# A change to a kernel

A Trainium2 kernel in raw Bass. Each change is traced through the code before it is run; then its result is given, and at the end why.

## The inputs

From the reference program:

~~~python
kernel_name = 'mk_adaln_d1_jaxref_r8_8ff9f5'
~~~

The reference program's inputs, by name, type and shape:

~~~text
L0_attn_x: float32 [8, 1024, 128]
L0_attn_ln1_w: float32 [128]
L0_attn_mu_r: float32 [128]
L0_attn_mu_k: float32 [128]
L0_attn_mu_v: float32 [128]
L0_attn_mu_w: float32 [128]
L0_attn_mu_g: float32 [128]
L0_attn_Wr: float32 [128, 128]
L0_attn_Wk: float32 [128, 128]
L0_attn_Wv: float32 [128, 128]
L0_attn_Wg: float32 [128, 128]
L0_attn_Wo: float32 [128, 128]
L0_attn_w0: float32 [128]
L0_attn_wA: float32 [128, 64]
L0_attn_wB: float32 [64, 128]
L0_attn_u: float32 [16, 8]
L0_attn_gn_w: float32 [16, 8]
L0_attn_gn_b: float32 [16, 8]
L0_attn_ln2_w: float32 [128]
L0_attn_ffn_w1: float32 [128, 512]
L0_attn_ffn_w2: float32 [512, 128]
L0_ffn_Wg: float32 [8, 128]
L0_ffn_W1: float32 [8, 512, 128]
L0_ffn_b1: float32 [8, 512]
L0_ffn_Wo: float32 [128, 256]
L0_ffn_bo: float32 [128]
L0_c: float32 [8, 128]
L0_wmod: float32 [128, 768]
~~~

## The kernel

This version passes the check below. Parts that the changes do not touch are left out, as marked.

~~~python
from contextlib import ExitStack
import numpy as np
import concourse.bass as bass
from concourse import mybir
F32 = mybir.dt.float32
F32R = mybir.dt.float32r
I32 = mybir.dt.int32
ALU = mybir.AluOpType
ACT = mybir.ActivationFunctionType
AX_X = mybir.AxisListType.X
P = 128
EPS_LN = 1e-5
# ... lines 13 to 18 left out
GATE, TAGS, ROW = P, 2 * P, 2 * P + TAG
PACK = 1 << 12
WHOLE = float(3 << 22)
class Signals:
    def __init__(self, nc, block, names, lists):
        self.by_name = {n: nc.alloc_semaphore(f"{block}_{n}") for n in names}
        for n, k in lists.items():
            self.by_name[n] = [nc.alloc_semaphore(f"{block}_{n}{i}") for i in range(k)]
# ... lines 27 to 32 left out
class Router:
    PEAK, FIRST, SECOND, DEN, GAIN, NEXT, TOP, CODE, FLAG, GAP = range(10)
    TWO_FOUND, CHOSEN, TAGGED, PLACED, STEPS = 7, 14, 25, 27, 30
    def __init__(self, dve, stepped, rank, codes, hits, mask, sel, pos, tot, off, carry_on, small, share):
# ... lines 37 to 41 left out
        self.rank = rank.unsqueeze(1).broadcast_to([P, self.groups, self.experts])
        self.codes = codes.unsqueeze(1).broadcast_to([P, self.groups, self.classes])
# ... lines 44 to 49 left out
    def row(self, i):
        return self.small[:, i, :]
    def wide(self, i, width):
        return self.small[:, i, :].unsqueeze(2).broadcast_to([P, self.groups, width])
    def peak(self, lg):
        self.did(self.chained().tensor_reduce(self.row(self.PEAK), lg, AX_X, ALU.max))
# ... lines 56 to 59 left out
    def first_place(self):
        self.did(self.chained().tensor_reduce(self.row(self.FIRST), self.hits, AX_X, ALU.max))
# ... lines 62 to 65 left out
    def second(self):
        self.did(self.chained().tensor_reduce(self.row(self.SECOND), self.hits, AX_X, ALU.max))
# ... lines 68 to 71 left out
    def second_place(self):
        self.did(self.chained().tensor_reduce(self.row(self.NEXT), self.hits, AX_X, ALU.max))
    def top(self):
        self.did(self.chained().tensor_tensor(self.row(self.TOP), self.row(self.FIRST), self.row(self.NEXT), ALU.max))
    def bottom(self):
        self.did(self.chained().tensor_tensor(self.row(self.CODE), self.row(self.FIRST), self.row(self.NEXT), ALU.min))
    def code(self):
        self.did(self.chained().scalar_tensor_tensor(out=self.row(self.CODE), in0=self.row(self.TOP), scalar=float(self.experts),
                                                     in1=self.row(self.CODE), op0=ALU.mult, op1=ALU.add))
    def select(self):
        self.did(self.chained().tensor_tensor(self.sel, self.codes, self.wide(self.CODE, self.classes), ALU.is_equal))
    def total(self, lg):
        self.did(self.chained().tensor_reduce(self.row(self.DEN), lg, AX_X, ALU.add))
    def denominator(self):
        self.did(self.chained().scalar_tensor_tensor(out=self.row(self.DEN), in0=self.row(self.DEN), scalar=EPS_TOPK,
                                                     in1=self.row(self.GAIN), op0=ALU.mult, op1=ALU.add))
    def one_more(self):
        self.did(self.chained().tensor_scalar(self.row(self.DEN), self.row(self.DEN), 1.0, None, ALU.add))
    def first_share(self):
        self.did(self.chained().reciprocal(self.share[:, 0], self.row(self.DEN)))
    def second_share(self):
        self.did(self.chained().tensor_tensor(self.share[:, 1], self.share[:, 0], self.row(self.GAIN), ALU.mult))
    def share_sum(self, tags):
        self.did(self.chained().tensor_tensor(tags[:, :, BOTH], self.share[:, 0], self.share[:, 1], ALU.add))
    def flag(self):
        self.did(self.chained().tensor_tensor(self.row(self.FLAG), self.row(self.FIRST), self.row(self.NEXT), ALU.is_gt))
    def gap(self):
        self.did(self.chained().tensor_tensor(self.row(self.GAP), self.share[:, 0], self.share[:, 1], ALU.subtract))
    def flagged_gap(self):
        self.did(self.chained().tensor_tensor(self.row(self.GAP), self.row(self.GAP), self.row(self.FLAG), ALU.mult))
    def low_share(self, tags):
        self.did(self.chained().tensor_tensor(tags[:, :, LOW], self.share[:, 1], self.row(self.GAP), ALU.add))
    def high_share(self, tags):
        self.did(self.chained().tensor_tensor(tags[:, :, HIGH], self.share[:, 0], self.row(self.GAP), ALU.subtract))
# ... lines 106 to 112 left out
    def rows(self):
        self.did(self.chained().tensor_reduce(self.row(self.TOP), self.pos, AX_X, ALU.add))
    def whole_rows(self, dest):
        self.did(self.chained().tensor_copy(dest, self.row(self.TOP)))
# ... lines 117 to 171 left out
def after(eng, sem, tile, step=1, k=1):
# ... lines 173 to 176 left out
def build(nc, ins, out):
# ... lines 178 to 182 left out
    E, H2, _ = ins["L0_ffn_W1"].shape
    HE = H2 // 2
    NT = 512
    NQ = NT // P
    TPB = T // NT
    TILES = B * TPB
    RG = 4 * NQ
    CLASSES, STRIDE = E * (E - 1) // 2, TILES * NT + P
# ... lines 191 to 195 left out
    b1_dram = nc.dram_tensor("b1_scratch", (2, E * H2), F32, kind="Internal").ap()
    EARLY = TILES - 4
    pay_dram = nc.dram_tensor("tokens_scratch", (EARLY * NT, D), F32, kind="Internal").ap()
    sorted_dram = nc.dram_tensor("sorted_scratch", (CLASSES * STRIDE + P, ROW), F32, kind="Internal").ap()
    out_rows = out.rearrange("b t d -> (b t) d")
    early_groups = (EARLY * NT - (CLASSES - 1) * P) // P // 2 * 2
    late_groups = TILES * NT // P + CLASSES - 1 - early_groups
    assert 0 < early_groups <= P and late_groups <= P
    with ExitStack() as keep:
        ident = keep.enter_context(nc.sbuf_tensor("ident", [P, P], F32))
        with nc.sbuf_tensor("h_all", [P, TILES, NQ, P], F32) as h_all:
            pass
        w_hi, w_lo = (keep.enter_context(nc.sbuf_tensor(n, [P, E, H2], F32R)) for n in ("w_hi", "w_lo"))
        assert 2 * E * H2 <= TILES * NT and H2 == NT
        logits = keep.enter_context(nc.sbuf_tensor("logits", [P, TILES * NQ, E], F32))
        expert_rank = keep.enter_context(nc.sbuf_tensor("expert_rank", [P, E], F32))
        out_w = keep.enter_context(nc.sbuf_tensor("out_w", [P, NH2, P], F32))
        tags = keep.enter_context(nc.sbuf_tensor("tags", [P, EARLY * NQ - RG, TAG], F32))
        state_rows = keep.enter_context(nc.sbuf_tensor("state_rows", [P, max(DK * (1 + T), 2 * RG * ROW)], F32))
        last_rows = state_rows[:, 0:2 * RG * ROW].rearrange("p (g c) -> p g c", c=ROW)
        end_table = keep.enter_context(nc.sbuf_tensor("end_table", [1, CLASSES], I32))
        dest = keep.enter_context(nc.sbuf_tensor("dest", [P, TILES * NQ], I32))
        below, ones = (keep.enter_context(nc.sbuf_tensor(n, [P, P], F32)) for n in ("below", "ones"))
        starts, codes, pair_steps = (keep.enter_context(nc.sbuf_tensor(n, [P, CLASSES], F32)) for n in ("starts", "codes", "pair_steps"))
        column = keep.enter_context(nc.sbuf_tensor("column", [P, 1], F32))
        row_table, pair_table = (keep.enter_context(nc.sbuf_tensor(n, [1, early_groups + late_groups], I32)) for n in ("row_table", "pair_table"))
        work, done = keep.enter_context(nc.sbuf_tensor("work", [P, 8, CLASSES], F32)), keep.enter_context(nc.sbuf_tensor("done", [P, 1 + CLASSES], F32))
        at = keep.enter_context(nc.sbuf_tensor("at", [P, 4], F32))
        hits, mask = (keep.enter_context(nc.sbuf_tensor(n, [P, RG, E], F32)) for n in ("hits", "mask"))
        sel, pos = (keep.enter_context(nc.sbuf_tensor(n, [P, RG, CLASSES], F32)) for n in ("sel", "pos"))
        tot, off, carry_on = (keep.enter_context(nc.sbuf_tensor(n, [P, CLASSES, 1 + RG], F32)) for n in ("tot", "off", "carry_on"))
        small, share = keep.enter_context(nc.sbuf_tensor("small", [P, 10, RG], F32)), keep.enter_context(nc.sbuf_tensor("share", [P, 2, RG], F32))
        with nc.sbuf_tensor("rs_prod", [P, 2, 4, NT], F32) as rs_prod:
            pass
        bias_all = keep.enter_context(nc.sbuf_tensor("bias_all", [P, E * H2], F32R))
        assert E * H2 == 8 * NT
        kept = (w_hi, w_lo, out_w, logits, expert_rank, tags, state_rows, last_rows, end_table, dest, below, ones, starts, codes, pair_steps, column, row_table, pair_table,
                work, done, at, hits, mask, sel, pos, tot, off, carry_on, small, share, rs_prod, bias_all, early_groups, late_groups, EARLY)
        signals = attention_block(nc, ins, x_rows, mods_dram, pay_dram, sorted_dram, out_rows, b1_dram, ident, h_all, kept,
                                  B, D, H, DK, LORA, NF, E, NT, NQ, TPB, TILES)
        signals.reset(nc)
        expert_block(nc, ins, out_rows, sorted_dram, ident, kept,
                     B, D, E, HE, NH2, NT, NQ, TPB, TILES)
def attention_block(nc, ins, x_rows, mods_dram, pay_dram, sorted_dram, out_rows, b1_dram, ident, h_all, kept,
                    B, D, H, DK, LORA, NF, E, NT, NQ, TPB, TILES):
# ... lines 241 to 245 left out
    (w_hi, w_lo, out_w, logits, expert_rank, tags, state_rows, last_rows, end_table, dest, below, ones, starts, codes, pair_steps, column, row_table, pair_table,
     work, done, at, hits, mask, sel, pos, tot, off, carry_on, small, share, rs_prod, bias_all, early_groups, late_groups, early) = kept
    NH2 = out_w.shape[1]
    RG = hits.shape[1]
    CLASSES, STRIDE = sel.shape[2], TILES * NT + P
    H2 = w_hi.shape[2]
# ... lines 252 to 257 left out
    MIX_R, MIX_K, MIX_V, MIX_W, MIX_G = (row - ROW_MUR for row in (ROW_MUR, ROW_MUK, ROW_MUV, ROW_MUW, ROW_MUG))
# ... lines 259 to 264 left out
    with ExitStack() as ctx:
        def sb(name, shape, dt=F32):
            return ctx.enter_context(nc.sbuf_tensor(name, shape, dt))
        def bank(name):
            return ctx.enter_context(nc.psum_tensor(name, [P, 512], F32))
# ... lines 270 to 276 left out
        gate_w = sb("gate_w", [P, E])
        gate_rows = sb("gate_rows", [E, P])
# ... lines 279 to 293 left out
        b1_raw, b1_hi, b1_lo = (h_all[0:E, i].rearrange("e q d -> e (q d)") for i in range(B1_TILE, B1_TILE + 3))
# ... lines 295 to 333 left out
        assert E <= len(w_full)
        s = Signals(nc, "attention", (
            "vectors_in weights_in more_in cond_in ident_zero ident_ready wpad_zero consts_ready route_consts "
            "cols_ps cols_ready selectors_part gate_ps gate_ready silu_ready cT_ps cT_ready "
            "mod_ps mod_copied mod_step mod_ready mod_stored first_mods_ps first_mods_ready setup_step weights_step mix_ready "
            "ln1_stats ln1_mv ln1_ve ln1_rstd xn1_ready h_scaled h_ready ssq1_ready rms1_ve rms1_rstd hn_ready "
            "hnT_ps hnT_ready hnlo_ready k_ps v_ps vT_ready "
            "lora_ps lora_ready w_ps expw_ready d_ready r_ps r_ready "
            "g_ps silu_set ruk_ready bonus_ps bonus_ready red_even red_odd "
            "o_ready cen_ps osq_ready var_ready sd_ready rsg_ready onorm_ready onT_ps wo_ready ogated_ready wo_ps x1_ready "
            "ssq3_ready rms2_ve rms2_rstd h2_ready h2T_ps h2T_ready h2lo_ready ffn2_ps y_ready y_gated x2_ready "
            "shift1_ready shift2_ready scan_ready rs_ready kv_ready ln2_stats ln2_mv ln2_ve ln2_rstd xn4_ready h3_scaled h3_ready h3T_ps h3T_ready logits_ps logits_ready "
            "small_ps small_ready expert_in expert_ps expert_hi expert_lo b1_ready b1_stored bias_in route_step exps_ready ranks_ps totals_ps totals_ready unlisted_ready blank_stored last_staged gates_in gates_spread last_listed tags_set out_w_in listed table_step table_ps").split(),
            {"early_in": 2, "late_in": 2, "x_loaded": 2, "xre_loaded": 2, "x2_stored": 2, "h3_stored": 2, "staged": 2, "listed": 2, "v_spread": SPREADS,
             "ffn1_ps": NF, "gelu_ready": NF})
        MAX_LAG = 11
        CONSTS, ROUTE_CONSTS = 6 + DK, 36
        BIAS_AT, CLEAR_AT = 5, 1
        TABLE_AT = early + ROUTE_LAG
        WEIGHTS_AT, FIRST_PRODUCT_AT, GATE_AT, FIRST_KEY_AT = 2, 1, 5, 1
        ROWS_AT, EXPERTS_AT = TILES + 5, TILES + 4
        GATES_AT = ROWS_AT + 1
        CH = NT // P
        VECTOR_EXPERTS = E
        def beside(t, tile, work, *args):
            if isinstance(t, int) and t == tile:
                work(*args)
        def run_pipeline(step, before):
            for it in range(TILES + MAX_LAG):
                if it in before:
                    before[it]()
                step(lambda lag: [(it - lag, (it - lag) % 2, (it - lag) // TPB)] if 0 <= it - lag <= LAST else [],
                     lambda lag: [((it - ROUTE_LAG - lag) // BATCH) for _ in range(1)
                                  if (it - ROUTE_LAG - lag) % BATCH == 0 and 0 <= (it - ROUTE_LAG - lag) // BATCH < BATCHES])
        def quarters(ap):
            return ap.rearrange("p (q d) -> p q d", q=NQ)
        def mod_row(which, batch):
            row = mods_early[:, batch % 2, which, :] if which < GA else mods_late[:, batch % 2, which - GA, :]
            return row.unsqueeze(1).broadcast_to([P, NQ, P])
# ... lines 373 to 379 stand in the diff
                sp.dma_start(xin[p][:], x_rows[t]).then_inc(s["x_loaded"][p], 16)
            def load_early(b):
                sp.dma_start(mods_early[:, b % 2], mods_dram[b, SA:GA, :].unsqueeze(0).broadcast_to([P, 2, P])).then_inc(s["early_in"][b % 2], 16)
            def load_late(b):
                sp.dma_start(mods_late[:, b % 2], mods_dram[b, GA:GB, :].unsqueeze(0).broadcast_to([P, 3, P])).then_inc(s["late_in"][b % 2], 16)
            sp.dma_start(c_rows, ins["L0_c"]).then_inc(s["cond_in"], 16)
            sp.dma_start(staged[:, 0:6, :].rearrange("p a d -> p (a d)"), ins["L0_wmod"]).then_inc(s["cond_in"], 16)
            for row, name in ((ROW_LN1, "ln1_w"), (ROW_MUR, "mu_r"), (ROW_MUK, "mu_k"), (ROW_MUV, "mu_v"),
                              (ROW_MUW, "mu_w"), (ROW_MUG, "mu_g"), (ROW_W0, "w0"), (ROW_LN2, "ln2_w")):
                sp.dma_start(rows[row:row + 1, :], ins["L0_attn_" + name].rearrange("(a d) -> a d", a=1)) \
                    .then_inc(s["vectors_in"], 16)
            sp.dma_start(rows[ROW_U:ROW_U + 1, :].rearrange("a (h k) -> a h k", h=H),
                         ins["L0_attn_u"].rearrange("(a h) k -> a h k", a=1)).then_inc(s["vectors_in"], 16)
            for i, name in enumerate(("gn_w", "gn_b")):
                sp.dma_start(gn_rows[i:i + 1, :].rearrange("a (h j) -> a h j", h=H),
                             ins["L0_attn_" + name].rearrange("(a h) j -> a h j", a=1)).then_inc(s["vectors_in"], 16)
            for tile in range(2):
                load_tokens(tile, tile)
            sp.wait_ge(s["wpad_zero"], 2)
            sp.dma_start(wa[:, 0:LORA], ins["L0_attn_wA"]).then_inc(s["weights_in"], 16)
            sp.wait_ge(s["mod_ps"], 2)
            for i, name in enumerate(("Wk", "Wv", "Wr", "Wg")):
                sp.dma_start(staged[:, i, :], ins["L0_attn_" + name]).then_inc(s["weights_in"], 16)
            sp.wait_ge(s["mod_ready"], 1)
            sp.dma_start(mods_dram, mod_rows).then_inc(s["mod_stored"], 16)
            sp.dma_start(w1_full, ins["L0_attn_ffn_w1"]).then_inc(s["weights_in"], 16)
            sp.dma_start(wb[0:LORA, :], ins["L0_attn_wB"]).then_inc(s["weights_in"], 16)
            sp.wait_ge(s["mod_stored"], 16)
            load_early(1)
            load_late(1)
            for j in range(DK):
                sp.dma_start(wo[j * H:(j + 1) * H, :],
                             ins["L0_attn_Wo"].rearrange("(h j) d -> j h d", j=DK)[j]).then_inc(s["more_in"], 16)
            sp.dma_start(w2[:], ins["L0_attn_ffn_w2"].rearrange("(c p) d -> p c d", p=P)).then_inc(s["more_in"], 16)
            sp.dma_start(gate_rows[:], ins["L0_ffn_Wg"]).then_inc(s["more_in"], 16)
            sp.dma_start(b1_raw, ins["L0_ffn_b1"]).then_inc(s["more_in"], 16)
            def store_blank():
                sp.wait_ge(s["unlisted_ready"], 2)
                sp.dma_start(sorted_dram[CLASSES * STRIDE:], unlisted[:, 0:ROW]).then_inc(s["blank_stored"], 16)
            def store_bias():
                sp.wait_ge(s["b1_ready"], 2)
                for i, half in enumerate((b1_hi, b1_lo)):
                    sp.dma_start(b1_dram[i].rearrange("(e h) -> e h", e=E), half.bitcast(F32)).then_inc(s["b1_stored"], 16)
            def spread_bias():
                sp.wait_ge(s["b1_stored"], 32)
                sp.wait_ge(s["expert_ps"], E)
                for i in range(2):
                    sp.dma_start(bias_all[i:i + 1, :].bitcast(F32), b1_dram[i:i + 1, :]).then_inc(s["bias_in"], 16)
            def spread_value(idx, t, p):
                after(sp, s["vT_ready"], t)
                if idx < SPREADS:
                    after(sp, s["kv_ready"], t - 1, DK, idx + SPREADS + 1)
                else:
                    after(sp, s["kv_ready"], t, DK, idx - SPREADS + 1)
                j = ORDER[idx]
                sp.dma_start(v_spread[idx % SPREADS][:], vT[p][j * H:(j + 1) * H, :].unsqueeze(1).broadcast_to([H, DK, NT])) \
                    .then_inc(s["v_spread"][idx % SPREADS], 16)
            def step(tile, batch):
                for t, p, b in tile(0):
                    if t >= 2:
                        after(sp, s["xn1_ready"], t - 2)
                        load_tokens(t, p)
                for t, p, b in tile(2):
                    if p == 1 and b + 2 < B:
                        after(sp, s["h_ready"], t)
                        load_early(b + 2)
                for t, p, b in tile(8):
                    if p == 0 and 0 < b < B - 1:
                        after(sp, s["h3_ready"], t - 1)
                        after(sp, s["y_gated"], t - 1)
                        load_late(b + 1)
                for t, p, b in tile(3):
                    spread_value(2, t, p)
                    spread_value(3, t, p)
                    spread_value(4, t, p)
                    spread_value(5, t, p)
                for t, p, b in tile(8):
                    after(sp, s["h3_ready"], t)
                    if not isinstance(t, int) or t < early:
                        sp.dma_start(pay_tiles[t], h3[p][:]).then_inc(s["h3_stored"][p], 16)
                    else:
                        sp.wait_ge(s["rs_ready"], TILES * DK)
                        sp.dma_start(last_rows[:, (t - early) * NQ + RG:(t - early + 1) * NQ + RG, 0:P], h3[p][:]).then_inc(s["h3_stored"][p], 16)
                for t, p, b in tile(7):
                    after(sp, s["x2_ready"], t)
                    sp.dma_start(out_tiles[t], x2[p][:]).then_inc(s["x2_stored"][p], 16)
                for t, p, b in tile(3):
                    spread_value(6, t, p)
# ... lines 468 to 492 left out
            def stage_pair(r, m):
                if r < LISTED - 1:
                    first, k = r * RG + 2 * m, m % 2
# ... lines 496 to 500 left out
                    sp.dma_start(stage[k][:, :, 0:P], pay_groups[:, first:first + 2, :]).then_inc(s["staged"][k], 16)
                    sp.dma_start(stage[k][:, :, GATE:TAGS], mods_dram[first * P // (TPB * NT), GB:GB + 1, :].unsqueeze(0).broadcast_to([P, 2, P])) \
                        .then_inc(s["staged"][k], 16)
                    sp.dma_start(stage[k][:, :, TAGS:], tags[:, first:first + 2, :]).then_inc(s["staged"][k], 16)
            def load_last_rows():
# ... lines 506 to 509 left out
                for i in range(2 * BATCH // TPB):
                    first = i * TPB * NQ
                    sp.dma_start(last_rows[:, first, GATE:TAGS], mods_dram[early // TPB - BATCH // TPB + i, GB:GB + 1, :].broadcast_to([P, P])).then_inc(s["gates_in"], 16)
# ... lines 513 to 519 left out
            sp.wait_ge(s["bias_in"], 32)
            sp.wait_ge(s["blank_stored"], 16)
        @block.gpsimd
        def _(pool):
# ... lines 524 to 538 left out
            for e in range(E):
                pool.memset(expert_rank[:, e:e + 1], float(E - e)).then_inc(s["route_consts"], 1)
            pool.memset(ones[:], 1.0).then_inc(s["route_consts"], 1)
            pool.memset(carry_on[:], 1.0).then_inc(s["route_consts"], 1)
            for i in range(E - 1):
                first, end = i * (2 * E - i - 1) // 2, (i + 1) * (2 * E - i - 2) // 2
                pool.iota(codes[:, first:end], [[-1, end - first]], base=E * (E - i) + E - i - 1, channel_multiplier=0, allow_small_or_imprecise_dtypes=True) \
                    .then_inc(s["route_consts"], 1)
                if first < end - 1:
                    pool.memset(pair_steps[:, first:end - 1], float(H2 * PACK)).then_inc(s["route_consts"], 1)
                pool.memset(pair_steps[:, end - 1:end], float(H2 + (i + 3 - E) * H2 * PACK if i < E - 2 else 0)).then_inc(s["route_consts"], 1)
# ... lines 550 to 555 left out
            pool.iota(starts[:], [[STRIDE, CLASSES]], base=0, channel_multiplier=0, allow_small_or_imprecise_dtypes=True).then_inc(s["route_consts"], 1)
# ... lines 557 to 560 left out
            def list_pair(r, m):
# ... lines 562 to 565 left out
                for n in range(2 * m, 2 * m + 2):
                    g = r * RG + n
                    if r < LISTED - 1:
                        pool.indirect_dma_start(sorted_dram, bass.IndirectOffsetOnAxis(ap=dest[:, g:g + 1], axis=0), stage[k][:, n % 2, :], None).then_inc(s["listed"][k], 16)
                    else:
                        pool.indirect_dma_start(sorted_dram, bass.IndirectOffsetOnAxis(ap=dest[:, g:g + 1], axis=0), last_rows[:, n, :], None).then_inc(s["last_listed"], 16)
# ... lines 572 to 711 left out
        @block.scalar
        def _(act):
# ... lines 714 to 728 left out
            def keep_gate():
                act.wait_ge(s["gate_ps"], 1)
                act.activation(gate_w[:], ps_m[:, 0:E], ACT.Copy).then_inc(s["gate_ready"], 1)
# ... lines 732 to 735 left out
            def normalize(dst, src, scale, shift, done):
                for q in range(NQ):
                    ins_ = act.activation(dst[:, q, :], src[:, q, :], ACT.Identity, scale=scale[:, q:q + 1], bias=shift[:, q:q + 1])
# ... lines 739 to 743 left out
            def step(tile, batch):
# ... lines 745 to 748 left out
                for t, p, b in tile(8):
                    after(act, s["logits_ps"], t)
                    act.activation(logits[:, t * NQ:(t + 1) * NQ, :].rearrange("p q e -> p (q e)"), ps_m[:, 0:NQ * E], ACT.Copy) \
# ... lines 752 to 760 left out
                for r in batch(1):
# ... lines 762 to 764 left out
                    act.activation(tot[:, :, 1:1 + RG], ps_m[:, 0:RG * CLASSES].rearrange("p (g e) -> p e g", e=CLASSES), ACT.Copy) \
# ... lines 766 to 810 left out
                for t, p, b in tile(3):
                    after(act, s["var_ready"], t)
                    act.activation(sd_g[:], var_g[:], ACT.Sqrt, scale=1.0 / DK, bias=eps_gn[:]).then_inc(s["sd_ready"], 1)
# ... lines 814 to 822 left out
                for t, p, b in tile(1):
                    after(act, s["w_ps"], t)
                    act.activation(exp_w[:], ps_f[0][:], ACT.Exp, bias=cols[:, ROW_W0:ROW_W0 + 1]).then_inc(s["expw_ready"], 1)
# ... lines 826 to 830 left out
                for t, p, b in tile(7):
# ... lines 832 to 834 left out
                    beside(t, LAST, round_experts, 7, E)
# ... lines 836 to 841 left out
            def load_experts():
# ... lines 843 to 846 left out
                for e in range(E):
                    act.dma_start(rs_prod[:, e // 4, e % 4].rearrange("p (c d) -> p c d", d=P), w_dram[e]).then_inc(s["expert_in"], 16)
            def spread_gates():
                act.wait_ge(s["gates_in"], 16 * 2 * BATCH // TPB)
                for i in range(2 * BATCH // TPB):
                    first = i * TPB * NQ
                    ins_ = act.activation(last_rows[:, first + 1:first + TPB * NQ, GATE:TAGS],
                                          last_rows[:, first:first + 1, GATE:TAGS].broadcast_to([P, TPB * NQ - 1, P]), ACT.Copy)
                ins_.then_inc(s["gates_spread"], 1)
            def round_experts(first, end):
                act.wait_ge(s["y_ready"], TILES)
                for e in range(first, end):
                    act.wait_ge(s["expert_ps"], e + 1)
                    act.activation(w_full[e][:], split_banks[e % SPLIT_BANKS][:], ACT.Copy)
                    act.activation(w_hi[:, e], split_banks[e % SPLIT_BANKS][:], ACT.Copy).then_inc(s["expert_hi"], 1)
# ... lines 862 to 870 left out
        @block.tensor
        def _(pe):
# ... lines 873 to 890 left out
            def await_weights():
# ... lines 892 to 895 left out
                pe.transpose(ps_m[:, 0:E], gate_rows[:], ident[0:E, 0:E]).then_inc(s["gate_ps"], 1)
# ... lines 897 to 922 left out
            def step(tile, batch):
# ... lines 924 to 940 left out
                for t, p, b in tile(8):
# ... lines 942 to 947 left out
                    beside(t, LAST - 1, turn_experts, SPLIT_BANKS, E)
# ... lines 949 to 968 left out
                for t, p, b in tile(8):
                    after(pe, s["h3T_ready"], t)
                    for q in range(NQ):
                        mm = pe.matmul(ps_m[:, q * E:(q + 1) * E], h3T[:, q * P:(q + 1) * P], gate_w[:], start=True, stop=True)
# ... lines 973 to 978 left out
                for r in batch(1):
                    pe.wait_ge(s["logits_ready"], min((r + 1) * BATCH + 1, TILES))
                    pe.wait_ge(s["route_step"], r * Router.STEPS + Router.CHOSEN)
                    pe.matmul(ps_m[:, 0:RG * CLASSES], ones[:], sel[:].rearrange("p g e -> p (g e)"), start=True, stop=True).then_inc(s["totals_ps"], 1)
# ... lines 983 to 1027 left out
                for r in batch(1):
                    pe.wait_ge(s["totals_ready"], r + 1)
                    after(pe, s["gelu_ready"][3], min(r * BATCH + ROUTE_LAG - 4, LAST))
                    pe.matmul(ps_m[:, 0:RG * CLASSES], below[:], sel[:].rearrange("p g e -> p (g e)"), start=True, stop=True).then_inc(s["ranks_ps"], 1)
# ... lines 1032 to 1037 left out
            def turn_experts(first, end):
                pe.wait_ge(s["expert_in"], 16 * E)
                for e in range(first, end):
# ... lines 1041 to 1053 left out
        @block.vector
        def _(dve):
# ... lines 1056 to 1064 left out
            dve.tensor_copy(bonus_w[:].rearrange("p (j h) -> p j h", h=H), head_of_key[:].unsqueeze(1).broadcast_to([P, DK, H]))
            dve.scalar_tensor_tensor(out=center_w[:].rearrange("p (j h) -> p j h", h=H),
                                     in0=head_of_val[:].unsqueeze(1).broadcast_to([P, DK, H]), scalar=-1.0 / DK,
# ... lines 1068 to 1120 left out
            def scan(idx, p):
                first = 0.0 if p == 0 else state[idx][:, NT:NT + 1]
                dve.tensor_tensor_scan(state[idx][:, 1 + p * NT:1 + (p + 1) * NT], decay[:], kv[idx % 2][:], first, ALU.mult, ALU.add) \
                    .then_inc(s["scan_ready"], 1)
            def step(tile, batch):
# ... lines 1126 to 1146 left out
                for r in batch(3):
                    dve.wait_ge(s["ranks_ps"], r + 1)
                    router.positions(ps_m[:, 0:RG * CLASSES].rearrange("p (g e) -> p g e", e=CLASSES))
# ... lines 1150 to 1182 left out
                for t, p, b in tile(5):
                    after(dve, s["rsg_ready"], t)
                    dve.tensor_tensor(o_norm[:].rearrange("p (q j h) -> p q j h", q=NQ, h=H),
                                      ps_k1[:].rearrange("p (q j h) -> p q j h", q=NQ, h=H),
                                      rs_g[:].unsqueeze(2).broadcast_to([P, NQ, DK, H]), ALU.mult).then_inc(s["onorm_ready"], 1)
# ... lines 1188 to 1331 left out
            def early_table():
                dve.wait_ge(s["route_step"], LISTED * Router.STEPS)
                table = Table(dve, s["table_step"], 0, off[:], starts[:], pair_steps[:], ones[:, 0:CLASSES], column[:], work[:], done[:], at[:, 0:2], STRIDE)
# ... lines 1335 to 1342 left out
            def late_table():
                dve.wait_ge(s["route_step"], BATCHES * Router.STEPS)
                table = Table(dve, s["table_step"], Table.EARLY_STEPS, off[:], starts[:], pair_steps[:], ones[:, 0:CLASSES], column[:], work[:], done[:], at[:, 2:4], STRIDE)
# ... lines 1346 to 1354 left out
                p = LAST % 2
                after(dve, s["y_gated"], LAST)
                after(dve, s["xre_loaded"][p], LAST // TPB, 16, 16)
                dve.tensor_tensor(x2[p][:], h_all[:, LAST], x2[p][:], ALU.add).then_inc(s["x2_ready"], 1)
            def gate_last():
                dve.wait_ge(s["y_ready"], TILES)
                await_row(dve, s["late_in"], LAST // TPB)
                dve.tensor_tensor(h_all[:, LAST], h_all[:, LAST], mod_row(GA, LAST // TPB), ALU.mult).then_inc(s["y_gated"], 1)
            def experts_rest():
                for e in range(VECTOR_EXPERTS):
                    dve.wait_ge(s["expert_hi"], e + 1)
                    dve.wait_ge(s["x2_ready"], E + e + 1)
                    dve.tensor_tensor(w_lo[:, e], w_full[e][:], w_hi[:, e].bitcast(F32), ALU.subtract).then_inc(s["expert_lo"], 1)
            run_pipeline(step, {WEIGHTS_AT: prepare_weights, BIAS_AT: split_bias, TABLE_AT: early_table})
            dve.wait_ge(s["route_step"], BATCHES * Router.STEPS)
            dve.tensor_copy(end_table[:], off[0:1, :, RG:RG + 1].rearrange("p e g -> p (e g)"))
            late_table()
            dve.wait_ge(s["table_ps"], 1)
            for first, n, of in ((0, early_groups, 0), (early_groups, late_groups, 2)):
                dve.tensor_copy(row_table[:, first:first + n], ps_m[0:1, of * P:of * P + n])
                dve.tensor_scalar(pair_table[:, first:first + n], ps_m[0:1, (of + 1) * P:(of + 1) * P + n], float(H2 * PACK), None, ALU.add)
            dve.wait_ge(s["expert_lo"], E)
    return s
def expert_block(nc, ins, out_rows, sorted_dram, ident, kept,
                 B, D, E, HE, NH2, NT, NQ, TPB, TILES):
    (w_hi, w_lo, out_w, logits, expert_rank, tags, state_rows, last_rows, end_table, dest, below, ones, starts, codes, pair_steps, column, row_table, pair_table,
     work, done, at, hits, mask, sel, pos, tot, off, carry_on, small, share, rs_prod, bias_all, early_groups, late_groups, early) = kept
    H2 = 2 * HE
    RG = hits.shape[1]
    CLASSES, STRIDE = sel.shape[2], TILES * NT + P
    GROUPS = early_groups + late_groups
    PAIRS, EARLY_PAIRS = (GROUPS + 1) // 2, early_groups // 2
    LOADS, RESULTS = 6, 4
    LATE_BATCH, FILLS = early * NQ, 4
    with ExitStack() as ctx:
        def sb(name, shape, dt=F32):
            return ctx.enter_context(nc.sbuf_tensor(name, shape, dt))
# ... lines 1392 to 1398 stand in the diff
        half = [sb(f"half{i}", [P, HE]) for i in range(2)]
        glu = [sb(f"glu{i}", [P, 2, HE]) for i in range(2)]
        gT = [sb(f"gT{i}", [P, NH2, 2 * P]) for i in range(2)]
        res = [sb(f"res{i}", [P, 2, P]) for i in range(RESULTS)]
        ps_t = [bank(f"ps_t{i}") for i in range(2)]
        ps_a, ps_b = ([bank(f"ps_{n}{i}") for i in range(2)] for n in ("a", "b"))
        ps_n, ps_y = bank("ps_n"), bank("ps_y")
        s = Signals(nc, "experts", (
            "small_in parts_set xT_ps xT_hi_ready xT_lo_ready a_ps b_ps sig_a_ready sig_b_ready half_ready glu_a glu_b glu_ready "
            "gT_ps gT_ready y_ps biased res_ready listed filled").split(),
            {"x_in": LOADS, "stored": RESULTS})
        def members(k):
            return min(2, GROUPS - 2 * k)
        def count_to(k, ring):
            return sum(members(j) for j in range(k % ring, k + 1, ring))
        def slot(j):
            return 2 * (j // 2 % LOADS) + j % 2
        def share_of(j, which):
            return xg[:, slot(j), TAGS + which:TAGS + which + 1]
        block = ctx.enter_context(nc.Block())
        @block.sync
        def _(sp):
            def load_group(j):
                k = j // 2
                if k >= LOADS and j % 2 == 0:
                    sp.wait_ge(s["stored"][(k - LOADS) % RESULTS], 16 * count_to(k - LOADS, RESULTS))
                row = sp.value_load(row_table[0:1, j:j + 1], min_val=0, max_val=CLASSES * STRIDE)
                sp.dma_start(xg[:, slot(j), :], sorted_dram[bass.ds(row, P), :]).then_inc(s["x_in"][k % LOADS], 16)
            for j in range(2 * LOADS):
                load_group(j)
                if j == 1:
                    sp.dma_start(out_b[:], ins["L0_ffn_bo"].unsqueeze(0).broadcast_to([P, P])).then_inc(s["small_in"], 16)
            for j in range(2 * LOADS, GROUPS):
                if j == early_groups:
                    sp.wait_ge(s["listed"], 16 * RG)
                    sp.wait_ge(s["filled"], 16 * CLASSES)
                load_group(j)
        @block.tensor
        def _(pe):
            def turn(k):
                n = members(k)
                pe.wait_ge(s["x_in"][k % LOADS], 16 * count_to(k, LOADS))
                if k >= 2:
                    pe.wait_ge(s["xT_lo_ready"], k - 1)
                for i in range(n):
                    mm = pe.transpose(ps_t[k % 2][:, i * P:(i + 1) * P], xg[:, 2 * (k % LOADS) + i, 0:P], ident[:])
# ... lines 1445 to 1451 stand in the diff
                pe.matmul(dst[:], xT_lo[k % 2][:, cols_of], w_first, start=False, stop=True).then_inc(done_, 1)
            def group(k, i):
                j = 2 * k + i
                both = pe.value_load(pair_table[0:1, j:j + 1], min_val=0, max_val=(E - 1) * H2 * (PACK + 1))
                low, high = ((e).with_bounds(min_val=0, max_val=(E - 1) * H2) for e in (both & (PACK - 1), both >> 12))
                if i == 0:
                    pe.wait_ge(s["xT_hi_ready"], k + 1)
                    pe.wait_ge(s["xT_lo_ready"], k + 1)
                if j >= 2:
                    pe.wait_ge(s["glu_ready"], j - 1)
                expert(ps_a[j % 2], low, k, i, s["a_ps"])
                expert(ps_b[j % 2], high, k, i, s["b_ps"])
            def turn_glu(k):
                pe.wait_ge(s["glu_ready"], 2 * k + members(k))
                if k >= 1:
                    pe.wait_ge(s["gT_ready"], k)
                for h in range(NH2):
                    for i in range(members(k)):
                        mm = pe.transpose(ps_n[:, (2 * h + i) * P:(2 * h + i + 1) * P], glu[k % 2][:, i, h * P:(h + 1) * P], ident[:])
                mm.then_inc(s["gT_ps"], 1)
            def project(k):
                pe.wait_ge(s["gT_ready"], k + 1)
                if k >= 1:
                    pe.wait_ge(s["res_ready"], k)
                for i in range(members(k)):
# ... lines 1477 to 1483 stand in the diff
                if k + 1 < PAIRS:
                    turn(k + 1)
                if k >= 1:
                    turn_glu(k - 1)
                if members(k) == 2:
                    group(k, 1)
                if k >= 1:
                    project(k - 1)
            turn_glu(PAIRS - 1)
            project(PAIRS - 1)
        @block.scalar
        def _(act):
            def round_pair(k):
                n = members(k)
                act.wait_ge(s["xT_ps"], k + 1)
                if k >= 2:
                    act.wait_ge(s["b_ps"], 2 * (k - 1))
                act.activation(xT_hi[k % 2][:, 0:n * P], ps_t[k % 2][:, 0:n * P], ACT.Copy).then_inc(s["xT_hi_ready"], 1)
            def gates(j):
                act.wait_ge(s["a_ps"], j + 1)
                if j >= 2:
                    act.wait_ge(s["glu_ready"], j - 1)
                act.activation(sig[j % 2][:, 0], ps_a[j % 2][:, HE:H2], ACT.Sigmoid).then_inc(s["sig_a_ready"], 1)
                act.wait_ge(s["b_ps"], j + 1)
                act.activation(sig[j % 2][:, 1], ps_b[j % 2][:, HE:H2], ACT.Sigmoid).then_inc(s["sig_b_ready"], 1)
            def keep_glu(k):
                n = members(k)
                act.wait_ge(s["gT_ps"], k + 1)
                if k >= 2:
                    act.wait_ge(s["y_ps"], k - 1)
# ... lines 1514 to 1520 stand in the diff
                    fill_end(c)
                gates(2 * k)
                if k + 1 < PAIRS:
                    round_pair(k + 1)
                if k >= 1:
                    keep_glu(k - 1)
                if members(k) == 2:
                    gates(2 * k + 1)
            keep_glu(PAIRS - 1)
        @block.gpsimd
        def _(pool):
            def scatter(k, i):
                j = 2 * k + i
                pool.wait_ge(s["res_ready"], k + 1)
                pool.indirect_dma_start(out_rows, bass.IndirectOffsetOnAxis(ap=share_of(j, ID).bitcast(I32), axis=0), res[k % RESULTS][:, i, :], None,
                                        bounds_check=TILES * NT - 1, oob_is_err=False, compute_op=ALU.add).then_inc(s["stored"][k % RESULTS], 16)
            def list_late():
                for n in range(RG):
                    g = LATE_BATCH + n
                    pool.indirect_dma_start(sorted_dram, bass.IndirectOffsetOnAxis(ap=dest[:, g:g + 1], axis=0), last_rows[:, RG + n, :], None).then_inc(s["listed"], 16)
            list_late()
            for k in range(PAIRS):
                if k >= 1:
                    scatter(k - 1, 0)
                    scatter(k - 1, 1)
            for i in range(members(PAIRS - 1)):
                scatter(PAIRS - 1, i)
            for i in range(RESULTS):
                pool.wait_ge(s["stored"][i], 16 * sum(members(k) for k in range(i, PAIRS, RESULTS)))
        @block.vector
        def _(dve):
            def rest_pair(k):
                n = members(k)
                dve.wait_ge(s["xT_hi_ready"], k + 1)
                if k >= 2:
                    dve.wait_ge(s["b_ps"], 2 * (k - 1))
                dve.tensor_tensor(xT_lo[k % 2][:, 0:n * P], ps_t[k % 2][:, 0:n * P], xT_hi[k % 2][:, 0:n * P].bitcast(F32), ALU.subtract) \
                    .then_inc(s["xT_lo_ready"], 1)
            def low_half(j):
                dve.wait_ge(s["sig_a_ready"], j + 1)
                dve.scalar_tensor_tensor(out=ps_a[j % 2][:, 0:HE], in0=ps_a[j % 2][:, 0:HE], scalar=share_of(j, LOW), in1=sig[j % 2][:, 0],
                                         op0=ALU.mult, op1=ALU.mult).then_inc(s["glu_a"], 1)
            def high_half(j):
                dve.wait_ge(s["sig_b_ready"], j + 1)
                if j >= 2:
                    dve.wait_ge(s["glu_ready"], j - 1)
                dve.scalar_tensor_tensor(out=half[j % 2][:], in0=ps_b[j % 2][:, 0:HE], scalar=share_of(j, HIGH), in1=sig[j % 2][:, 1],
                                         op0=ALU.mult, op1=ALU.mult).then_inc(s["glu_b"], 1)
            def join(j):
                k = j // 2
                dve.wait_ge(s["glu_a"], j + 1)
                dve.wait_ge(s["glu_b"], j + 1)
                if k >= 2:
                    dve.wait_ge(s["gT_ps"], k - 1)
                dve.tensor_tensor(glu[k % 2][:, j % 2, :], ps_a[j % 2][:, 0:HE], half[j % 2][:], ALU.add).then_inc(s["glu_ready"], 1)
            def bias(k, i):
                j = 2 * k + i
                dve.wait_ge(s["y_ps"], k + 1)
                dve.scalar_tensor_tensor(out=ps_y[:, i * P:(i + 1) * P], in0=out_b[:], scalar=share_of(j, BOTH), in1=ps_y[:, i * P:(i + 1) * P],
                                         op0=ALU.mult, op1=ALU.add).then_inc(s["biased"], 1)
            def finish(k):
                n, first = members(k), slot(2 * k)
                dve.wait_ge(s["biased"], 2 * k + n)
                if k >= RESULTS:
# ... lines 1585 to 1592 stand in the diff
            for k in range(PAIRS):
                low_half(2 * k)
                high_half(2 * k)
                if k + 1 < PAIRS:
                    rest_pair(k + 1)
                join(2 * k)
                if members(k) == 2:
                    low_half(2 * k + 1)
                    high_half(2 * k + 1)
                    join(2 * k + 1)
                if k >= 1:
                    bias(k - 1, 0)
                if k >= 1:
                    bias(k - 1, 1)
                if k >= 1:
                    finish(k - 1)
            for i in range(members(PAIRS - 1)):
                bias(PAIRS - 1, i)
            finish(PAIRS - 1)
_INS = ["L0_attn_x", "L0_attn_ln1_w", "L0_attn_mu_r", "L0_attn_mu_k", "L0_attn_mu_v", "L0_attn_mu_w", "L0_attn_mu_g",
        "L0_attn_Wr", "L0_attn_Wk", "L0_attn_Wv", "L0_attn_Wg", "L0_attn_Wo", "L0_attn_w0", "L0_attn_wA", "L0_attn_wB",
        "L0_attn_u", "L0_attn_gn_w", "L0_attn_gn_b", "L0_attn_ln2_w", "L0_attn_ffn_w1", "L0_attn_ffn_w2",
        "L0_ffn_Wg", "L0_ffn_W1", "L0_ffn_b1", "L0_ffn_Wo", "L0_ffn_bo", "L0_c", "L0_wmod"]
def kernel(**inputs):
    import concourse.bacc as bacc
    from concourse.bass_utils import run_bass_kernel_spmd
    nc = bacc.Bacc("TRN2", target_bir_lowering=False, num_devices=1)
    arrays, args = {}, {}
    for name in _INS:
        a = np.ascontiguousarray(inputs[name])
        arrays[f"in_{name}"] = a
        args[name] = nc.dram_tensor(f"in_{name}", a.shape, mybir.dt.from_np(a.dtype), kind="ExternalInput").ap()
    shape = inputs["L0_attn_x"].shape
    out = nc.dram_tensor("out_0", shape, F32, kind="ExternalOutput").ap()
    build(nc, args, out)
    r = run_bass_kernel_spmd(nc, [arrays], core_ids=[0])
    return r.results[0]["out_0"]
~~~

## The check

Each version is built for the chip and then run in the instruction-level simulator with its race detector on. The run must end, and the outputs must be finite and agree with the reference within bounds. A version can fail by a data race, a semaphore race, a deadlock, NaN or inf, wrong values, a read of memory that it has not written, or a refusal by the build. The simulator fills memory that was never written with NaN and refuses most reads of bytes that still belong to an earlier tile.

## Change 1, to the kernel above

~~~diff
--- before.py
+++ after.py
@@ -373,7 +373,7 @@
         def await_row(eng, loaded, batch):
             if batch > 0:
                 eng.wait_ge(loaded[batch % 2], 16 * ((batch + 1) // 2))
-        block = ctx.enter_context(nc.Block())
+        block = ctx.enter_context(nc.Block(no_gpsimd_drain=True))
         @block.sync
         def _(sp):
             def load_tokens(t, p):
@@ -1392,7 +1392,7 @@
         def bank(name):
             return ctx.enter_context(nc.psum_tensor(name, [P, 512], F32))
         out_b = sb("out_b", [P, P])
-        parts_f, parts = sb("parts_f", [2, P]), sb("parts", [2, P], F32R)
+        parts_f, parts = sb("parts_f", [P, P]), sb("parts", [P, P], F32R)
         xg = sb("xg", [P, 2 * LOADS, ROW])
         xT_hi, xT_lo = ([sb(f"{n}{i}", [P, 2 * P], F32R) for i in range(2)] for n in ("xT_hi", "xT_lo"))
         sig = [sb(f"sig{i}", [P, 2, HE]) for i in range(2)]
@@ -1445,7 +1445,7 @@
                 mm.then_inc(s["xT_ps"], 1)
             def expert(dst, first, k, i, done_):
                 cols_of = slice(i * P, (i + 1) * P)
-                w_first, w_rest, bias = (w[:, bass.ds(first, H2)] for w in (w_hi[:].rearrange("p e h -> p (e h)"), w_lo[:].rearrange("p e h -> p (e h)"), bias_all[0:2]))
+                w_first, w_rest, bias = (w[:, bass.ds(first, H2)] for w in (w_hi[:].rearrange("p e h -> p (e h)"), w_lo[:].rearrange("p e h -> p (e h)"), bias_all))
                 pe.matmul(dst[:], parts[:], bias, start=True, stop=False)
                 pe.matmul(dst[:], xT_hi[k % 2][:, cols_of], w_first, start=False, stop=False)
                 pe.matmul(dst[:], xT_hi[k % 2][:, cols_of], w_rest, start=False, stop=False)
@@ -1477,7 +1477,7 @@
                     for h in range(NH2):
                         mm = pe.matmul(ps_y[:, i * P:(i + 1) * P], gT[k % 2][:, h, i * P:(i + 1) * P], out_w[:, h, :], start=(h == 0), stop=(h == NH2 - 1))
                 mm.then_inc(s["y_ps"], 1)
-            pe.wait_ge(s["parts_set"], 2)
+            pe.wait_ge(s["parts_set"], 3)
             turn(0)
             for k in range(PAIRS):
                 group(k, 0)
@@ -1514,7 +1514,8 @@
                 act.activation(gT[k % 2][:, :, 0:n * P], ps_n[:].rearrange("p (h c) -> p h c", h=NH2)[:, :, 0:n * P], ACT.Copy).then_inc(s["gT_ready"], 1)
             def fill_end(c):
                 row = act.value_load(end_table[0:1, c:c + 1], min_val=0, max_val=CLASSES * STRIDE)
-                act.dma_start(sorted_dram[bass.ds(row, P), :], sorted_dram[CLASSES * STRIDE:, :]).then_inc(s["filled"], 16)
+                act.dma_start(sorted_dram[bass.ds(row, P), :].rearrange("(a r) c -> a (r c)", a=P // 8), sorted_dram[CLASSES * STRIDE:, :].rearrange("(a r) c -> a (r c)", a=P // 8)) \
+                    .then_inc(s["filled"], 16)
             round_pair(0)
             for k in range(PAIRS):
                 for c in range(FILLS * k, min(FILLS * (k + 1), CLASSES)):
@@ -1585,8 +1586,10 @@
                     dve.wait_ge(s["stored"][k % RESULTS], 16 * count_to(k - RESULTS, RESULTS))
                 y = ps_y[:, 0:n * P].rearrange("p (i d) -> p i d", i=n)
                 dve.tensor_tensor(res[k % RESULTS][:, 0:n], y, xg[:, first:first + n, GATE:TAGS], ALU.mult).then_inc(s["res_ready"], 1)
-            dve.memset(parts_f[:], 1.0).then_inc(s["parts_set"], 1)
+            dve.memset(parts_f[:], 0.0).then_inc(s["parts_set"], 1)
             dve.wait_ge(s["parts_set"], 1)
+            dve.memset(parts_f[0:2, :], 1.0).then_inc(s["parts_set"], 1)
+            dve.wait_ge(s["parts_set"], 2)
             dve.tensor_copy(parts[:], parts_f[:]).then_inc(s["parts_set"], 1)
             dve.wait_ge(s["small_in"], 16)
             rest_pair(0)
~~~

### Trace

1. Hunks, in order.
 - The attention block becomes `nc.Block(no_gpsimd_drain=True)`. This touches the end of the first block, ahead of `signals.reset(nc)`.
 - `parts_f` and `parts` grow from [2, P] to [P, P].
 - In `expert`, the moving bias operand changes from `bias_all[0:2]` to `bias_all`, so its contraction goes from 2 to 128 partitions. The banks are `ps_a` and `ps_b`.
 - PE waits for `parts_set` at 3 instead of 2.
 - `fill_end` reshapes both DRAM sides to 16 rows of 8*ROW elements; semaphore `filled`.
 - DVE zeroes `parts_f`, waits, writes ones to rows 0:2, waits, then copies to `parts`.

2. The drain flag. Which Pool work could outlive the block? The visible Pool tail is `indirect_dma_start` from `list_pair`, incrementing `s["listed"][k]` or `s["last_listed"]`. These are asynchronous DMAs: the Trainium skill says the ordering available for them is the full completion increment on their semaphore. With the drain gone, the expert block's gathers of `sorted_dram` need those waits. Lines 513 to 519 (end of the SP stream) and 572 to 711 (rest of the Pool stream) are left out, so the waits on `last_listed` cannot be quoted.
   What about Pool compute? The printed set-up memsets and iotas increment `route_consts`, counted by `ROUTE_CONSTS`, and they feed routing. Toward its end DVE has `dve.wait_ge(s["table_ps"], 1)`, which comes after the uses of `codes`, `starts` and `pair_steps`. Nothing printed is left uncovered. A small risk stays with the unseen Pool tail and with the reset of its semaphores.

3. Space for `parts`. Per partition, [2, P] and [P, P] are both 128*4 = 512 bytes, and an allocation of fewer partitions reserves those bytes on all partitions. The growth is zero, and later addresses do not move.

4. DVE sequence. memset 0.0 brings `parts_set` to 1; `wait_ge 1`; memset of rows 0:2 to 1.0 brings it to 2; `wait_ge 2`; `tensor_copy(parts, parts_f)` brings it to 3. The overlapping write on rows 0 and 1 is ordered by the first wait, and the copy's read by the second. These increments all come from DVE in a chain, so value 3 can only mean the copy has completed. PE's `wait_ge(s["parts_set"], 3)` precedes `turn(0)` and thus the first `expert`. Had it stayed at 2 it would have passed early; it was moved. Rows 0:2 start at partition 0 and the source is SBUF, so the operands are legal. The copy's F32R output is the same kind as before.

5. Shapes of the bias matmul. Stationary `parts[:]` is [128, 128]. Moving `bias_all[:, bass.ds(first, H2)]` is [128, 512], since `H2 == NT` and NT = 512. The output `dst[:]` is [128, 512], one 2 KiB bank. `bias_all` is now indexed as a tensor handle and not a slice of one; a handle's index with a column slice gives an access pattern just as `bias_all[0:2]` did. `first` is bounded by (E-1)*H2, so its last slice ends at E*H2, the width of the tensor. `start=True` is on this matmul and the following ones have `start=False`, so accumulation in the bank begins as before.

6. Which bytes do partitions 2..127 of `bias_all` hold? Under the name `bias_all` the only printed writes are `sp.dma_start(bias_all[i:i + 1, :].bitcast(F32), ...)` for i = 0, 1. Rows 2..127 have no writer by that name. If those bytes were never written, they would be NaN.
   The allocation order matters. `rs_prod` [P, 2, 4, NT] is allocated inside a `with` that only passes, so its space is released, and `bias_all` [P, E * H2] is the next allocation. `assert E * H2 == 8 * NT` makes both 8*512*4 = 16384 bytes per partition, at the same start if the released space is reused, which is what the pair of lines is arranged for.
   `load_experts` does `act.dma_start(rs_prod[:, e // 4, e % 4].rearrange("p (c d) -> p c d", d=P), w_dram[e])`. With H2 = NT, E is 8. e = 0 fills [0,0], e = 3 fills [0,3], e = 4 fills [1,0], e = 7 fills [1,3]: all eight slots of 512 elements, on all 128 partitions. Every byte of rows 2..127 is thus written with finite input weights.

7. Is that write complete and ordered before the read? `turn_experts` has `pe.wait_ge(s["expert_in"], 16 * E)`, the full count of the eight DMAs, in the first block. SP then waits `expert_ps` at E before overwriting rows 0 and 1, and `bias_in` at 32 at the end of its stream. The reads come in the second block, after both. No printed line of the second block writes `bias_all` or `rs_prod`.

8. Does the alias itself get refused? These are raw SBUF tensors, not tiles of a pool with tracked slots, and the bytes are written memory. `h_all` is likewise used after its own `with` has closed. If the simulator tied bytes to the allocated name, rows 2..127 would be an error on the first bias matmul; this is the largest remaining doubt. The code shows no such ownership step between the two names.

9. Values of that matmul. For output row m, the sum over k of parts[k, m] * bias_all[k, n] is hi + lo from k = 0, 1, plus 126 products 0 * finite weight = 0. The weights left there were not rounded to F32R, but a zero factor removes any rounding effect. The sum equals the old result.

10. The fill DMA. `sorted_dram` has CLASSES*STRIDE + P rows, so the source slice has 128 rows of ROW contiguous elements. With a = 16, r = 8, each side becomes [16, 8*ROW], the row step 8*ROW matching contiguous rows. The destination is `bass.ds(row, P)`, also 128 whole rows, and a dynamic offset does not alter the strides. Byte r of the source goes to byte r of the destination, as before. The outer size 16 on both sides gives k = 16 engines by the Trainium skill's DMA page, and the completion is still 16. SP's `wait_ge(s["filled"], 16 * CLASSES)` matches CLASSES issues. Source and destination do not meet: fills sit in class ranges below the blank area, and the DRAM-side regrouping involves no SBUF partition rule.

11. Weighing. The riskiest new access is the read of `bias_all` rows 2..127. It is closed by the `rs_prod` DMAs of `load_experts`, the assert `E * H2 == 8 * NT` and the wait `16 * E`, giving finite bytes times zero. Second is the missing Pool drain before the reset, whose deciding lines are partly unseen. Should a failure come, the first candidate is a refused read of those rows, then a semaphore race at the reset. The forecast is that the version passes.

Verdict before the run: it passes the check (chance of passing: 68 in 100).

### Result

The version read memory that it had not written, or went out of bounds.

~~~text
RuntimeError: Attempt to read data for sbuf tensor bias_all (id: 38) accessed memory that's potentially conflicting with
  - rs_prod (line 228, 
~~~

## Trying a fix

The message, cut after `rs_prod (line 228, `, refuses a read of `bias_all` whose bytes still belong to `rs_prod`. Both tensors take the same released space. `load_experts` writes all partitions of it as `rs_prod`, and `spread_bias` then rewrites only rows 0 and 1 as `bias_all`. The changed moving operand, from `bias_all[0:2]` to `bias_all`, makes the first bias matmul read rows 2 to 127 too. Step 8 raised this doubt but set it aside. A repair can write zeros to those rows under the name `bias_all`, after the last use of `rs_prod` and before that matmul. A DMA in the second block can start at partition 2, leaves the bias rows alone, and finds zeros in rows 2 to 127 of `parts_f`.

~~~diff
--- before.py
+++ after.py
@@ -1429,4 +1429,7 @@
                 if j == 1:
                     sp.dma_start(out_b[:], ins["L0_ffn_bo"].unsqueeze(0).broadcast_to([P, P])).then_inc(s["small_in"], 16)
+                    sp.wait_ge(s["parts_set"], 2)
+                    sp.dma_start(bias_all[2:P, :].bitcast(F32).rearrange("p (a d) -> p a d", d=P),
+                                 parts_f[2:P, :].unsqueeze(1).broadcast_to([P - 2, E * H2 // P, P])).then_inc(s["small_in"], 16)
             for j in range(2 * LOADS, GROUPS):
                 if j == early_groups:
@@ -1479,4 +1482,5 @@
                 mm.then_inc(s["y_ps"], 1)
             pe.wait_ge(s["parts_set"], 3)
+            pe.wait_ge(s["small_in"], 32)
             turn(0)
             for k in range(PAIRS):
@@ -1592,5 +1596,5 @@
             dve.wait_ge(s["parts_set"], 2)
             dve.tensor_copy(parts[:], parts_f[:]).then_inc(s["parts_set"], 1)
-            dve.wait_ge(s["small_in"], 16)
+            dve.wait_ge(s["small_in"], 32)
             rest_pair(0)
             for k in range(PAIRS):
~~~

The DMA gives rows 2 to 127 written zeros owned by `bias_all`. It starts after both memsets, and PE waits for it before `turn(0)`. `small_in` now counts two DMAs, so both of its waiters ask for 32, which neither can reach alone. DVE increments `parts_set` to 2 before any wait on SP, so no cycle arises, and no tensor or semaphore is added. What remains is the missing Pool drain with its unseen tail, and the reshaped fill, either of which the first fault may have hidden. Chance of passing: 80 in 100.

The patched version passed the check.

The run confirms that zeros written to rows 2 to 127 as `bias_all` cure the refused read, and neither the drain flag nor the fill raised a complaint; nothing was run on a chip. The three hunks of the patch were tested only together. The end of the Pool stream is among the left-out lines, so which waits cover the missing drain cannot be read here. The zero DMA stands ahead of `load_group(2)` on SP, so later loads are issued only after `parts_set` reaches 2. DVE's wait for the zeros comes from the shared `small_in`; the same DMA issued by ACT would leave SP's loads alone.

## Why change 1 failed

The rule is the simulator's, in line with the check's text: in most reads, this matmul's included, bytes last written under an earlier tensor's name may not be read under a later one until they are written under it. Before the change the slice `bias_all[0:2]` kept the read to the two rows that `spread_bias` had written.

A chip has no such owner tag. There the stale rows are finite weights, provided the inputs are finite, ordered by `16 * E` on `expert_in`, and multiplied by zero. By the printed lines the sum is unchanged, so the patch changes no value there: its zeros only give the rows a write under the new name, as the simulator asks.

The trace in hindsight. Step 8 went wrong. "These are raw SBUF tensors, not tiles of a pool with tracked slots, and the bytes are written memory" assumed that ownership is tracked for pool tiles only. The check's text says that the simulator "refuses most reads of bytes that still belong to an earlier tile", and step 6 had already shown that rows 2 to 127 have no printed writer under the new name. Those two facts give the failure. Step 8 named this outcome as the largest doubt, then set it aside because the code shows no ownership step. Its comparison with `h_all`, also used after its `with`, shows a tensor used under its own name, not bytes read under a later name.

Step 11 called the read closed by the `rs_prod` DMAs, the assert and the wait `16 * E`, which settle values and order but not ownership. Its second doubt, `no_gpsimd_drain=True`, also stands in the patched version, which raised no complaint in the simulator.

To carry over. When a change widens a read of a tensor that reuses a released tensor's space, check that every newly read row was written under the new name; finite leftovers times zero do not satisfy this simulator.
